# A change to a kernel

A Trainium2 kernel in raw Bass. Each change is traced through the code before it is run; then its result is given, and at the end why.

## The inputs

From the reference program:

~~~python
kernel_name = 'mk_gps_d2_gnn_r16_f355c3'
~~~

The reference program's inputs, by name, type and shape:

~~~text
x: float32 [625, 768]
src: int32 [10000]
dst: int32 [10000]
edge_type_3: int32 [10000]
node_type_3: int32 [625]
L0_gnn_node_emb: float32 [3, 128]
L0_gnn_w_rel1: float32 [3, 896, 896]
L0_gnn_w_root1: float32 [896, 896]
L0_gnn_b1: float32 [896]
L0_gnn_w_rel2: float32 [3, 896, 768]
L0_gnn_w_root2: float32 [896, 768]
L0_gnn_b2: float32 [768]
L0_gnn_w_rel3: float32 [3, 768, 768]
L0_gnn_w_root3: float32 [768, 768]
L0_gnn_b3: float32 [768]
L0_mix_W_qkv: float32 [768, 2304]
L0_mix_b_qkv: float32 [2304]
L0_mix_W_proj: float32 [768, 768]
L0_mix_b_proj: float32 [768]
L0_mix_random_features: float32 [256, 64]
L0_ffn_w_fc: float32 [192, 768]
L0_ffn_b_fc: float32 [192]
L0_ffn_w_proj: float32 [768, 192]
L0_ffn_b_proj: float32 [768]
L0_ffn_alpha_e: float32 [3]
L0_ffn_alpha_r: float32 [3]
L1_gnn_W: float32 [768, 768]
L1_gnn_b: float32 [768]
L1_mix_W_qkv: float32 [768, 2304]
L1_mix_W_proj: float32 [768, 768]
L1_mix_b_proj: float32 [768]
L1_mix_gamma: float32 [768]
L1_mix_beta: float32 [768]
L1_mix_random_features: float32 [256, 64]
L1_ffn_Wg_s: float32 [1, 768, 1536]
L1_ffn_Wu_s: float32 [1, 768, 1536]
L1_ffn_Wd_s: float32 [1, 1536, 768]
L1_ffn_Wg_r: float32 [8, 768, 1536]
L1_ffn_Wu_r: float32 [8, 768, 1536]
L1_ffn_Wd_r: float32 [8, 1536, 768]
L1_ffn_W_router: float32 [768, 8]
L1_ffn_expert_bias: float32 [8]
~~~

## The kernel

This version passes the check below. Parts that the changes do not touch are left out, as marked.

~~~python
from contextlib import ExitStack
import numpy as np
import concourse.bass as bass
from concourse import mybir
F32 = mybir.dt.float32
F32R = mybir.dt.float32r
BF16 = mybir.dt.bfloat16
F16 = mybir.dt.float16
I32 = mybir.dt.int32
U32 = mybir.dt.uint32
ALU = mybir.AluOpType
ACT = mybir.ActivationFunctionType
AX = mybir.AxisListType
P = 128
NODES = 625
TT = (NODES + P - 1) // P
TS = [min(P, NODES - P * t) for t in range(TT)]
ROWS = [(t, 0, P) for t in range(TT - 1)] + [(TT - 1, 0, 112), (TT - 1, 112, TS[TT - 1])]
HN = 314
NT = 2 * HN
D = 768
KD = D // P
EMB = 128
D1 = D + EMB
K1 = D1 // P
EDGES = 10000
EP = 125
ET = EDGES // EP
RELS = 3
# ... lines 30 to 35 left out
HP = 96
# ... lines 37 to 40 left out
RING_SLOTS = 2
def weight_view(w):
    return w.rearrange("(k p) n -> p k n", p=P)
class Ring:
    def __init__(self, k):
        self.raw = k.sb("ring_raw", [P, RING_SLOTS, WE_GNN], F32)
        self.hi = k.sb("ring_hi", [P, RING_SLOTS, WE_GNN], F32R)
        self.lo = k.sb("ring_lo", [P, RING_SLOTS, WE_GNN], F32R)
        self.loaded = [k.lasting_sem(f"ring_loaded{i}") for i in range(RING_SLOTS)]
# ... lines 50 to 52 left out
    def landed(self, g):
        return 16 * sum(self.parts[g % RING_SLOTS:g + 1:RING_SLOTS])
class Stream:
    def __init__(self, ring, chunks):
        self.ring, self.chunks, self.base = ring, chunks, len(ring.parts)
        ring.parts += [len(parts) for _, _, parts in chunks]
        self.freed = {}
        self.next = None
    def split(self, n):
        return self.ring.lo_done, self.base + n + 1
    def views(self, n):
        kt, cols, _ = self.chunks[n]
        slot = (self.base + n) % RING_SLOTS
        return [b[:, slot, 0:kt * cols].rearrange("p (k c) -> p k c", c=cols) for b in (self.ring.hi, self.ring.lo)]
def load_chunk(sp, st, n):
    g, ring = st.base + n, st.ring
    kt, cols, parts = st.chunks[n]
    if g >= RING_SLOTS:
        sp.wait_ge(ring.lo_done, g - RING_SLOTS + 1)
    dst = ring.raw[:, g % RING_SLOTS, 0:kt * cols].rearrange("p (k c) -> p k c", c=cols)
    for c0, c1, src in parts:
        sp.dma_start(dst[:, :, c0:c1], src).then_inc(ring.loaded[g % RING_SLOTS], 16)
# ... lines 75 to 82 stand in the diff
def ring_high(act, st, n):
    if n == len(st.chunks):
        act.wait_ge(*st.freed[n - RING_SLOTS])
        return ring_high(act, st.next, 0)
    if n >= RING_SLOTS:
        act.wait_ge(*st.freed[n - RING_SLOTS])
    g, ring = st.base + n, st.ring
    size = st.chunks[n][0] * st.chunks[n][1]
    act.wait_ge(ring.loaded[g % RING_SLOTS], ring.landed(g))
    act.activation(ring.hi[:, g % RING_SLOTS, 0:size], ring.raw[:, g % RING_SLOTS, 0:size], ACT.Copy).then_inc(ring.hi_done, 1)
def ring_low(dve, st, n):
    if n == len(st.chunks):
        return ring_low(dve, st.next, 0)
    g, ring = st.base + n, st.ring
    size = st.chunks[n][0] * st.chunks[n][1]
    raw, hi, lo = [b[:, g % RING_SLOTS, 0:size] for b in (ring.raw, ring.hi, ring.lo)]
# ... lines 99 to 105 left out
def attend_chunks(w_qkv):
    pw = weight_view(w_qkv)
    chunks = {}
    for c, n in enumerate(V_CHUNK):
        chunks[n] = (KD, 256, [(0, 256, pw[:, :, 2 * D + c * 256:2 * D + (c + 1) * 256])])
    for p, n in enumerate(PAIR_CHUNK):
        chunks[n] = (KD, 256, [(0, P, pw[:, :, p * P:(p + 1) * P]), (P, 2 * P, pw[:, :, D + p * P:D + (p + 1) * P])])
    return [chunks[n] for n in range(len(chunks))]
def square_chunks(w):
    return [one_chunk(w, 256, c * 256) for c in range(D // 256)]
def column_cuts(d_out):
    return [(c, min(256, d_out - c)) for c in range(0, d_out, 256)]
def rgcn_chunks(w_rel, w_root):
    d_in, d_out = w_root.shape
    sides, chunks = (w_rel[0], w_rel[1], w_rel[2], w_root), []
    for c, w in column_cuts(d_out):
        for group in (sides[0:2], sides[2:4]) if w == P else [(m,) for m in sides]:
            chunks.append((d_in // P, w * len(group),
                           [(w * i, w * (i + 1), weight_view(m)[:, :, c:c + w]) for i, m in enumerate(group)]))
    return chunks
def split_product(pe, out, lhs, rhs, first, last):
    for i, (a, b) in enumerate(((0, 0), (0, 1), (1, 0))):
        mm = pe.matmul(out, lhs[a], rhs[b], start=(first and i == 0), stop=(last and i == 2))
    return mm
def split_product_wide(pe, bank_pair, lhs, rhs, first, last):
    for i, (a, b) in enumerate(((0, 0), (0, 1), (1, 0))):
        for h in range(2):
            mm = pe.matmul(bank_pair[:, h, 0:HN], lhs[a], rhs(b, h),
                           start=(first and i == 0), stop=(last and i == 2))
# ... lines 135 to 167 left out
def phase_attend(k, name, second, rf=None):
    FUNC = ACT.Exp if second else ACT.Relu
    KV_SCALE = 1.0 / MF if second else 1.0 / (DH * MF)
    with ExitStack() as ctx:
        k.begin(ctx)
        st = k.streams[name]
# ... lines 174 to 222 left out
        def _(sp):
# ... lines 224 to 226 left out
            stream_loads(sp, st)
# ... lines 228 to 244 left out
        def _(pe):
            def values(c):
                pe.wait_ge(*st.split(V_CHUNK[c]))
                wh = st.views(V_CHUNK[c])
                for t in range(TT):
# ... lines 250 to 252 left out
                    for j in range(KD):
                        mm = split_product(pe, k.banks[i % 2][0:TS[t], 0:256],
# ... lines 255 to 257 left out
            def project_unit(p, u):
# ... lines 259 to 262 left out
                if u == 0:
                    pe.wait_ge(*st.split(n))
# ... lines 265 to 268 left out
                mm = split_product_wide(pe, qk_pair[a], [w[:, j, a * P:(a + 1) * P] for w in st.views(n)],
# ... lines 270 to 365 left out
            for a in range(2):
                mm = pe.transpose(k.banks[7][0:DH, a * P:(a + 1) * P], rfin[:, a, :], k.ident[:])
# ... lines 368 to 380 left out
        def _(act):
# ... lines 382 to 393 left out
            def qk_high(p, a, heads=(0, 1)):
# ... lines 395 to 400 left out
                for hd in heads:
# ... lines 402 to 404 left out
                    else:
                        ins = act.activation(dst, src, ACT.Identity, bias=bq[own(hd), a * PAIRS + p:a * PAIRS + p + 1])
# ... lines 407 to 432 left out
            for p in range(PAIRS):
# ... lines 434 to 484 left out
                if second:
                    if p >= 1:
                        act.wait_ge(s["at_out"], p)
                    for n, hd in enumerate((1, 0)):
                        act.wait_ge(s["at_mm"], 2 * p + n + 1)
                        act.activation(halves(den[own(hd), :]), num_pair(hd)[other(hd), :, 0:HN], ACT.Identity,
                                       bias=tiny[other(hd), 0:1]).then_inc(s["den_f"], 1)
# ... lines 492 to 643 left out
def phase_project(k, name, src, dst, edge_type, node_emb, node_type):
    flat = k.psum[:].rearrange("p b n -> p (b n)")
    with ExitStack() as ctx:
        k.begin(ctx)
        st = k.streams[name]
        at = k.gnn[:, RELS * TT * NT:(RELS * TT + 2 * KD) * NT].rearrange("p (j a n) -> p j a n", j=KD, a=2)
# ... lines 650 to 663 left out
        cuts = np.cumsum([0, RELS * ET, 2 * RELS * ET, ET, RELS * ET, STEPS, SW, NT, NT]).tolist()
# ... lines 665 to 714 left out
        def _(pe):
# ... lines 716 to 725 left out
            for c in range(3):
                pe.wait_ge(*st.split(c))
# ... lines 728 to 754 left out
        def _(act):
            for t in range(KD):
                act.activation(at[:, t, 0, :], at_f[:, t, :], ACT.Copy).then_inc(s["t_hi"], 1)
# ... lines 758 to 781 left out
        def _(dve):
# ... lines 783 to 811 left out
            def type_rows():
                dve.wait_ge(s["own_made"], 1)
                for g in range(1, 4):
                    rows = slice(32 * g, 32 * (g + 1))
                    ins = dve.tensor_scalar(own[rows, :], own[rows, :], -32.0 * g, None, ALU.add)
# ... lines 817 to 857 left out
            for j in range(KD):
                dve.wait_ge(s["t_hi"], j + 1)
                dve.tensor_tensor(at[:, j, 1, :], at_f[:, j, :], at[:, j, 0, :].bitcast(F32), ALU.subtract)\
# ... lines 861 to 899 left out
SW = TT * P
# ... lines 901 to 921 left out
GROUP = 8
# ... lines 923 to 928 left out
def window_pieces(n):
    first, slope = window_line(n // GROUP)
    w0, pieces = first + slope * (n % GROUP), []
# ... lines 932 to 938 left out
def phase_start(k, src, dst, edge_type, b_qkv, b_proj, rf):
    flat = k.psum[:].rearrange("p b n -> p (b n)")
    with ExitStack() as ctx:
# ... lines 942 to 967 left out
        def _(sp):
# ... lines 969 to 972 left out
            load_chunk(sp, k.streams["m0"], 0)
# ... lines 974 to 976 left out
            sp.dma_start(k.out_bias[:], b_proj.partition_broadcast(P)).then_inc(s["small_in"], 16)
            sp.dma_start(k.features_in[:], rf.rearrange("(a p) d -> p a d", p=P)).then_inc(s["small_in"], 16)
            load_chunk(sp, k.streams["m0"], 1)
# ... lines 980 to 983 left out
        def _(pool):
            pool.iota(iota_i[:], [[1, SW]], base=0, channel_multiplier=0).then_inc(s["iota_made"], 1)
            for g in range(ET // GROUP):
                first, slope = window_line(g)
                pool.iota(begin_i[:, g * GROUP:(g + 1) * GROUP], [[slope, GROUP]], base=first, channel_multiplier=0)\
# ... lines 989 to 991 left out
            pool.memset(k.ident[:], 0.0).then_inc(s["consts"], 1)
            pool.wait_ge(s["consts"], 1)
            pool.affine_select(out=k.ident[:], in_=k.ident[:], compare_op=ALU.not_equal, fill=1.0, base=0,
                               pattern=[[-1, P]], channel_multiplier=1).then_inc(s["consts"], 1)
        @block.vector
        def _(dve):
# ... lines 998 to 1003 left out
            def strips(g):
                at = slice(g * GROUP, (g + 1) * GROUP)
                columns = iota[0:EP, 0:WINDOW].rearrange("p (o w) -> p o w", o=1).broadcast_to([EP, GROUP, WINDOW])
                places = within[:, at].rearrange("p (j o) -> p j o", o=1).broadcast_to([EP, GROUP, WINDOW])
                dve.tensor_tensor(dst_hot[:, at, :], columns, places, ALU.is_equal).then_inc(s["strip"], 1)
            def low(i):
                t, j0, j1 = X_TURNS[i]
                dve.wait_ge(s["hi_done"], i + 1)
                at = slice(t * P, t * P + TS[t])
                dve.tensor_tensor(k.xt[:, j0:j1, 1, at], x_turned(j0, j1, TS[t]), k.xt[:, j0:j1, 0, at].bitcast(F32),
# ... lines 1014 to 1059 left out
        def _(act):
            def hot(n):
# ... lines 1062 to 1064 left out
                act.activation(away[:, i % 2, :], iota[0:EP, :], ACT.Abs, bias=minus[:, 0, n:n + 1]).then_inc(s["away"], 1)
                act.wait_ge(s["away"], i + 1)
                act.activation(src_hot[:, n % UNROLL, :], away[:, i % 2, :], ACT.Relu, bias=weight[:, 0, n:n + 1],
# ... lines 1068 to 1091 left out
        def _(pe):
            def turn(i):
# ... lines 1094 to 1099 left out
                for j in range(j0, j1):
                    mm = pe.transpose(k.banks[7][:, (j - j0) * P:(j - j0) * P + TS[t]], xn[0:TS[t], t, j * P:(j + 1) * P],
                                      k.ident[0:TS[t], 0:TS[t]])
# ... lines 1103 to 1108 left out
            for i in range(3):
                mm = pe.transpose(edges_t[:, i, :], edges_r[:, i, :], k.ident[0:ET, 0:ET])
# ... lines 1111 to 1129 left out
STEPS = RELS * ET // RECOUNT
def rgcn_plan(d_out):
    cuts, jobs, chunk_of, y_of, y_jobs = column_cuts(d_out), [], {}, {}, []
    chunks = 0
    for c, (_, w) in enumerate(cuts):
        groups = [(0, 1), (2, 3)] if w == P else [(0,), (1,), (2,), (3,)]
        for group in groups:
            for i, r in enumerate(group):
                chunk_of[c, r] = (chunks, i * w)
            rels = [r for r in group if r < RELS]
            if rels:
                for i, r in enumerate(rels):
                    y_of[c, r] = (len(y_jobs), i * w)
                y_jobs.append((c, rels))
            chunks += 1
        order = (("Y", 0), ("Y", 2), ("G", 0), ("G", 1), ("R", 3), ("G", 2)) if w == P else \
# ... lines 1146 to 1155 stand in the diff
        y = k.sb(f"{name}_y", [P, 2, TT, 2, 256], F32R)
        room = k.a[:].rearrange("p t d -> p (t d)")
        acc = room[:, RELS * NT:(RELS + 2) * NT].rearrange("p (m n) -> p m n", m=2)
        part = room[:, (RELS + 2) * NT:(RELS + 3) * NT]
        b = k.sb(f"{name}_b", [P, mt], F32)
        s = signals(k, name, (
            "small", "chain", "y_mm", "y_hi", "y_lo", "g_mm", "g_read", "h_f", "h_hi", "h_lo",
            "sum_mm", "sum_read", "ew_zero", "ew_mm", "ew_hi", "ew_lo"))
        if layer == 0:
# ... lines 1165 to 1168 left out
        for kind, c, r in jobs:
            if kind != "Y":
                g_at[c, r] = g_count
                g_count += cuts[c][1] // P
        y_read = {}
        for (c, r), (v, _) in y_of.items():
            y_read[v] = max(y_read.get(v, 0), g_at[c, r] + cuts[c][1] // P)
            st.freed[chunk_of[c, r][0]] = (s["y_mm"], TT * (v + 1))
        for c in range(len(cuts)):
            st.freed[chunk_of[c, RELS][0]] = (s["g_mm"], g_at[c, RELS] + cuts[c][1] // P)
        begins, seen = {}, set()
        for job in jobs:
            n = chunk_of[job[1], job[2]][0]
            if job[0] != "G" and n not in seen:
                seen.add(n)
                if layer == 0 and n + 1 < len(st.chunks):
                    begins[job] = n + 1
        ends = {chunk_of[c, r][0]: (kind, c, r) for kind, c, r in jobs if kind != "G"}
        splits = {job: n + RING_SLOTS for n, job in ends.items() if n + RING_SLOTS <= len(st.chunks)}
        block = ctx.enter_context(k.nc.Block())
        def width(c, r):
            return cuts[c][1] * len(y_jobs[y_of[c, r][0]][1])
        @block.sync
        def _(sp):
            sp.dma_start(b[:], bias.rearrange("(m p) -> p m", p=P), allow_slow_non_contiguous=True).then_inc(s["small"], 16)
            stream_loads(sp, st)
        @block.gpsimd
        def _(pool):
            k.clear_last(pool)
            if layer == 0:
# ... lines 1199 to 1206 left out
            if layer == 0:
                pool.wait_ge(k.summed, 16 * RELS)
        @block.tensor
        def _(pe):
# ... lines 1211 to 1218 left out
            def embed_products(n):
                w = st.chunks[n][1]
                pe.wait_ge(*st.split(n))
                if n >= 1:
                    pe.wait_ge(s["ew_lo"], n)
                for a, v in enumerate(st.views(n)):
                    mm = pe.matmul(k.banks[3][0:EMB_ROWS, 0:w], k.emb[:], v[:, KD, :], start=(a == 0), stop=(a == 1))
                mm.then_inc(s["ew_mm"], 1)
            if layer == 0:
# ... lines 1228 to 1230 left out
            for job in jobs:
                kind, c, r = job
                n, off = chunk_of[c, r]
                if kind == "Y":
                    w = width(c, r)
                    pe.wait_ge(*st.split(n))
                    wh = [v[:, :, off:off + w] for v in st.views(n)]
                    for t in range(TT):
# ... lines 1239 to 1245 stand in the diff
                        if layer == 0:
                            pe.wait_ge(s["ew_lo"], n + 1)
                            mm = pe.matmul(k.banks[i % 3][0:TS[t], 0:w], k.kind_rows[0:TYPE_ROWS, t * P:t * P + TS[t]],
                                           ew[0:TYPE_ROWS, n % 2, off:off + w], start=False, stop=True)
                        mm.then_inc(s["y_mm"], 1)
                        if t == EMBED_TILE and job in begins:
                            embed_products(begins[job])
                        if layer == 0 and i == 4:
                            sum_counts(2)
                    continue
                for m in range(cuts[c][1] // P):
# ... lines 1257 to 1260 left out
                    elif layer == 0:
                        pe.wait_ge(s["sum_read"], 2 * RELS)
                    if kind == "G":
                        v, col = y_of[c, r]
                        pe.wait_ge(s["y_lo"], TT * (v + 1))
# ... lines 1266 to 1271 left out
                    else:
                        pe.wait_ge(*st.split(n))
                        cols = slice(off + m * P, off + (m + 1) * P)
                        wh = [v[:, :, cols] for v in st.views(n)]
                        for j in range(full):
                            mm = split_product_wide(pe, pair, [v[:, j, :] for v in wh],
                                                    lambda b_, h: h_in(j)[:, b_, h * HN:(h + 1) * HN], j == 0, j == kt - 1)
                        if layer == 0:
                            pe.wait_ge(s["ew_lo"], n + 1)
                            for h in range(2):
                                mm = pe.matmul(pair[:, h, 0:HN], ew[0:TYPE_ROWS, n % 2, cols],
                                               k.kind_rows[0:TYPE_ROWS, h * HN:(h + 1) * HN], start=False, stop=True)
# ... lines 1284 to 1289 stand in the diff
                w = st.chunks[n][1]
                if n == 0:
                    act.wait_ge(s["ew_zero"], 1)
                if n >= 2:
                    act.wait_ge(*st.freed[n - 2])
                act.wait_ge(s["ew_mm"], n + 1)
                act.activation(ew[0:EMB_ROWS, n % 2, 0:w], k.banks[3][0:EMB_ROWS, 0:w], ACT.Copy).then_inc(s["ew_hi"], 1)
            if layer == 0:
                embed_high(0)
            ring_high(act, st, 1)
            for job in jobs:
# ... lines 1301 to 1315 left out
                if kind == "G" and r == 2:
                    for m in range(cuts[c][1] // P):
                        i = 2 * c + m
                        act.wait_ge(s["h_f"], i + 1)
                        act.activation(h_out(i)[:, 0, :], acc[:, m, :], ACT.Copy).then_inc(s["h_hi"], 1)
        @block.vector
        def _(dve):
            link = Link(dve, s["chain"])
            def inverse(r, h):
# ... lines 1325 to 1331 left out
                link(dve.tensor_tensor(k.inv[:, r, h * HN:(h + 1) * HN], cnt[:], pos[:], ALU.mult))
            def embed_low(n):
                w = st.chunks[n][1]
# ... lines 1335 to 1337 left out
            if layer == 0:
# ... lines 1339 to 1341 left out
            dve.wait_ge(s["small"], 16)
            for job in jobs:
                kind, c, r = job
                if kind == "Y":
                    v, w = y_of[c, r][0], width(c, r)
                    for t in range(TT):
                        i = TT * v + t
                        dve.wait_ge(s["y_hi"], i + 1)
                        dve.tensor_tensor(y[0:TS[t], v % 2, t, 1, 0:w], k.banks[i % 3][0:TS[t], 0:w],
                                          y[0:TS[t], v % 2, t, 0, 0:w].bitcast(F32), ALU.subtract).then_inc(s["y_lo"], 1)
                        if t == EMBED_TILE and job in begins:
                            embed_low(begins[job])
                        if layer == 0 and i in INVERSE_AT:
# ... lines 1355 to 1358 left out
                ms = cuts[c][1] // P
                for m in range(ms):
# ... lines 1361 to 1364 left out
                    if kind == "G" and r == 0:
                        if c > 0:
                            dve.wait_ge(s["h_lo"], 2 * (c - 1) + m + 1)
                        dve.tensor_tensor(halves(sum_), src, halves(k.inv[:, r, :]), ALU.mult).then_inc(s["g_read"], 1)
                        dve.wait_ge(s["g_read"], i + 1)
                    elif kind == "G":
                        dve.tensor_tensor(halves(part), src, halves(k.inv[:, r, :]), ALU.mult).then_inc(s["g_read"], 1)
# ... lines 1372 to 1381 left out
                    if kind == "G" and r == 2:
                        dve.tensor_scalar(sum_, sum_, 0.0, None, ALU.max).then_inc(s["h_f"], 1)
                        if m == ms - 1:
                            for m2 in range(ms):
                                o = 2 * c + m2
                                dve.wait_ge(s["h_hi"], o + 1)
                                dve.tensor_tensor(h_out(o)[:, 1, :], acc[:, m2, :], h_out(o)[:, 0, :].bitcast(F32),
                                                  ALU.subtract).then_inc(s["h_lo"], 1)
def turn_into(pe, k, src, t, banks):
    for j in range(KD):
        mm = pe.transpose(banks[j // 4][:, (j % 4) * P:(j % 4) * P + TS[t]], src[0:TS[t], j * P:(j + 1) * P],
                          k.ident[0:TS[t], 0:TS[t]])
# ... lines 1394 to 1397 left out
        ins = act.activation(k.xt[:, j0:j1, 0, t * P:t * P + TS[t]], src, ACT.Copy)
    return ins
def turned_low(dve, k, t, banks):
    for bank, (j0, j1) in zip(banks, ((0, 4), (4, KD))):
        src = bank[:, 0:(j1 - j0) * P].rearrange("p (j n) -> p j n", n=P)[:, :, 0:TS[t]]
        at = slice(t * P, t * P + TS[t])
        ins = dve.tensor_tensor(k.xt[:, j0:j1, 1, at], src, k.xt[:, j0:j1, 0, at].bitcast(F32), ALU.subtract)
# ... lines 1405 to 1418 left out
GELU_C = float(np.sqrt(2.0 / np.pi))
SPANS = ((0, EMBEDS[0]), (EMBEDS[0], EMBEDS[1]), (EMBEDS[1], EMBEDS[2]))
PREP_AT = 3
PREPS = 7
PARTS = ((0, 3), (3, TT))
# ... lines 1424 to 1430 stand in the diff
    LAST = len(cuts) - 1
    with ExitStack() as ctx:
        k.begin(ctx)
        st = k.streams[name]
        y = k.sb(f"{name}_y", [P, 2, TT, 2, W], F32R)
        acc = k.a[:].rearrange("p t d -> p (t d)")[:, RELS * NT:RELS * NT + TT * W].rearrange("p (t n) -> p t n", n=W)
        b = k.sb(f"{name}_b", [P, D], F32)
        inv_t = k.sb(f"{name}_inv", [P, TT, RELS], F32)
        bn3 = k.sb(f"{name}_bn", [P, TT, len(cuts), 6], F32)
# ... lines 1440 to 1447 left out
        cut = np.cumsum([0, 2 * KD * H_FF, 4 * D, 4 * NT]).tolist()
# ... lines 1449 to 1459 left out
        s = signals(k, name, (
            "small", "chain", "inv_turned", "inv_read", "y_mm", "y_hi", "y_lo", "g_mm", "g_read",
            "ffn_in", "scaled", "w_turned", "w_hi", "w_lo", "row_hi", "edge_set",
            "mv_ready", "root_ready", "shift_made", "xn_ready", "turned", "t_hi", "t_lo",
            "h_mm", "h_f", "g_in", "g_tanh", "h_g", "h_hi", "h_lo", "o_mm", "o_read",
            "mv2_ready", "root2_ready", "shift2_made", "xn2_ready", "turned2", "t2_hi", "t2_lo"))
        jobs = [(kind, c, r) for c in range(len(cuts))
                for kind, r in (("Y", 0), ("Y", 1), ("G", 0), ("Y", 2), ("G", 1), ("R", 3), ("G", 2))]
        body = jobs[:-2]
        y_at = {(c, r): RELS * c + r for c in range(len(cuts)) for r in range(RELS)}
# ... lines 1470 to 1475 left out
        for c in range(len(cuts)):
# ... lines 1477 to 1501 left out
                     half[0:HP, i:i + 1]) for i, c0, c1 in spans]
        @block.sync
        def _(sp):
            sp.dma_start(b[:], bias.partition_broadcast(P)).then_inc(s["small"], 16)
            sp.dma_start(al[:, 0:3], alpha_e.partition_broadcast(P)).then_inc(s["ffn_in"], 16)
# ... lines 1507 to 1516 stand in the diff
        @block.tensor
        def _(pe):
            def turn_weights(n):
                if n == 0:
                    pe.wait_ge(s["ffn_in"], 16 * 6)
                    pe.wait_ge(s["inv_read"], 1)
                else:
                    pe.wait_ge(s["w_lo"], n)
                if n < 3:
                    for jj in range(2):
                        for g in range(2):
                            c0, j = jj * H_FF + g * HP, 2 * n + jj
                            mm = pe.transpose(k.banks[7][:, c0:c0 + HP], fc[:, g, j * P:(j + 1) * P], k.ident[0:HP, 0:HP])
                else:
                    g, side = divmod(n - 3, 2)
                    for i in range(3):
                        mm = pe.transpose(k.banks[7][0:HP, i * P:(i + 1) * P], pr[:, 3 * side + i, g * HP:(g + 1) * HP], k.ident[:])
# ... lines 1534 to 1544 left out
            def root_tile(c, t):
# ... lines 1546 to 1548 left out
                wh = st.views(4 * c + 3)
                for j in range(kt):
                    mm = split_product(pe, g_bank(i)[0:TS[t], 0:W], [h_in(j)[:, a, t * P:t * P + TS[t]] for a in range(2)],
                                       [v[:, j, :] for v in wh], j == 0, j == kt - 1)
                mm.then_inc(s["g_mm"], 1)
            def turn_node(t):
                pe.wait_ge(s["xn_ready"], t + 1)
                if t == 0:
                    pe.wait_ge(s["y_lo"], RELS * len(cuts) * TT)
# ... lines 1558 to 1562 left out
            def hidden(u):
# ... lines 1564 to 1566 left out
                for j in range(KD):
                    mm = split_product(pe, hidden_bank(u)[0:HP, 0:c1 - c0],
# ... lines 1569 to 1571 left out
            def ffn_out(i):
                t, c = divmod(i, 2)
                if i == 0:
                    pe.wait_ge(s["edge_set"], 1)
                    pe.wait_ge(s["h_lo"], 2)
                if i == 6:
                    pe.wait_ge(s["h_lo"], 4)
                if i >= 4:
                    pe.wait_ge(s["o_read"], i - 3)
                for g in range(2):
                    rows = HP + 1 - g
                    mm = split_product(pe, out_bank(i)[0:TS[t], 0:CUT],
                                       [h[0:rows, g, a, t * P:t * P + TS[t]] for a in range(2)],
                                       [w1[0:rows, a, g, c * CUT:(c + 1) * CUT] for a in range(2)], g == 0, g == 1)
                mm.then_inc(s["o_mm"], 1)
            def turn_out(t):
                pe.wait_ge(s["xn2_ready"], t + 1)
# ... lines 1589 to 1599 stand in the diff
                    wh = st.views(4 * c + r)
                    for t in range(TT):
# ... lines 1602 to 1608 stand in the diff
                        mm.then_inc(s["y_mm"], 1)
                elif kind == "G":
                    pe.wait_ge(s["y_lo"], TT * (y_at[c, r] + 1))
                    for t in range(TT):
                        message_tile(c, r, t)
                else:
# ... lines 1615 to 1620 stand in the diff
            for t in range(3):
                root_tile(LAST, t)
            pe.wait_ge(s["y_lo"], TT * (y_at[LAST, 2] + 1))
            for t in range(3):
                message_tile(LAST, 2, t)
# ... lines 1626 to 1642 left out
        def _(act):
# ... lines 1644 to 1650 left out
            def root(n):
                t0, t1 = PARTS[n]
                act.wait_ge(s["mv_ready"], t1)
                act.activation(k.root[:, t0:t1], k.mv[:, t0:t1, 1], ACT.Sqrt, bias=eps[:, 0:1]).then_inc(s["root_ready"], 1)
            def normal(n):
                t0, t1 = PARTS[n]
                act.wait_ge(s["shift_made"], n + 1)
                for t in range(t0, t1):
# ... lines 1659 to 1661 left out
                    act.activation(xn(t)[0:ts, :], k.x[0:ts, t, :], ACT.Identity, bias=k.shift[0:ts, t:t + 1],
# ... lines 1663 to 1666 left out
            def hidden_in(u):
# ... lines 1668 to 1670 left out
                act.activation(sq[u], src, ACT.Square, bias=bf[:, g:g + 1]).then_inc(s["h_f"], 1)
                act.activation(hf[u], src, ACT.Identity, bias=bf[:, g:g + 1]).then_inc(s["h_f"], 1)
# ... lines 1673 to 1680 left out
            def root2(n):
                t0, t1 = PARTS[n]
                act.wait_ge(s["mv2_ready"], t1)
                act.activation(k.root[:, t0:t1], k.mv[:, t0:t1, 1], ACT.Sqrt, bias=eps[:, 0:1]).then_inc(s["root2_ready"], 1)
            def normal2(n):
                t0, t1 = PARTS[n]
                act.wait_ge(s["shift2_made"], n + 1)
                for t in range(t0, t1):
                    ts = TS[t]
                    act.activation(k.a[0:ts, t, :], k.x[0:ts, t, :], ACT.Identity, bias=k.shift[0:ts, t:t + 1],
# ... lines 1691 to 1695 left out
            for n, (kind, c, r) in enumerate(body):
# ... lines 1697 to 1704 left out
                if kind != "G" and 4 * c + r + RING_SLOTS <= len(st.chunks):
                    ring_high(act, st, 4 * c + r + RING_SLOTS)
# ... lines 1707 to 1739 left out
        def _(dve):
# ... lines 1741 to 1774 left out
            def message_sum(c, r, t):
# ... lines 1776 to 1778 left out
                dve.scalar_tensor_tensor(sum_, g_bank(i)[0:ts, 0:W], inv_t[0:ts, t, r:r + 1],
# ... lines 1780 to 1807 left out
            def hidden_low(u):
                c0, c1, g = UNITS_H[u]
                dve.wait_ge(s["h_hi"], u + 1)
                dve.tensor_tensor(h[0:HP, g, 1, c0:c1], hf[u], h[0:HP, g, 0, c0:c1].bitcast(F32), ALU.subtract)\
                    .then_inc(s["h_lo"], 1)
# ... lines 1813 to 1822 left out
                link(ins)
                dve.bn_aggr(k.mv[0:ts, t, :], k.bn[0:ts, t, :, :].rearrange("p h s -> p (h s)")).then_inc(s["mv2_ready"], 1)
            def scale2(n):
                dve.wait_ge(s["mv2_ready"], PARTS[n][1])
                inverse_root(dve, link, k, *PARTS[n], s["root2_ready"], n + 1).then_inc(s["shift2_made"], 1)
# ... lines 1828 to 1840 stand in the diff
                    for t in range(TT):
                        i = TT * v + t
                        dve.wait_ge(s["y_hi"], i + 1)
                        dve.tensor_tensor(y[0:TS[t], v % 2, t, 1, :], y_bank(i)[0:TS[t], 0:W],
                                          y[0:TS[t], v % 2, t, 0, :].bitcast(F32), ALU.subtract).then_inc(s["y_lo"], 1)
# ... lines 1846 to 1848 left out
                else:
                    for t in range(TT):
                        ins = message_sum(c, r, t)
                    if r == 2:
                        link(ins)
                        for t in range(TT):
                            ins = cut_stats(c, t)
# ... lines 1856 to 1861 stand in the diff
                    weights_low(n - PREP_AT)
                if n == PREP_AT + PREPS:
                    edge_rows()
            for t in range(3):
                root_sum(LAST, t)
# ... lines 1867 to 1900 left out
def gnn_block(k, I):
    with ExitStack() as ctx:
# ... lines 1903 to 1909 left out
        k.inv = k.a[:].rearrange("p t d -> p (t d)")[:, 0:RELS * NT].rearrange("p (r n) -> p r n", r=RELS)
        k.total_dram = k.nc.dram_tensor("count_total_dram", (P, TT * NT), F32).ap()
        k.kind_rows = k.sb("types_sb", [P, NT], F32R)
        k.emb = k.sb("emb_sb", [P, EMB_ROWS], F32R)
        phase_project(k, "p0", I["src"], I["dst"], I["edge_type_3"], I["L0_gnn_node_emb"], I["node_type_3"])
        hb = k.gnn[:, RELS * TT * NT:].rearrange("p (j a n) -> p j a n", j=K1, a=2)
# ... lines 1916 to 1924 stand in the diff
def phase_mix_out(k, name, b_proj, gamma, beta, x_src, bias, router, shared):
    UNITS = 3 * TT
    BANKS = 6
    with ExitStack() as ctx:
        k.begin(ctx)
        st = k.streams[name]
        room = k.sb(f"{name}_room", [P, 2 * TT * D], F32R)
        at = room[:, 0:KD * 2 * NT].rearrange("p (j a n) -> p j a n", j=KD, a=2)
# ... lines 1933 to 1937 left out
        rows = k.sb(f"{name}_rows", [P, 4, D], F32)
        bp, gm, bt, bg = [rows[:, i, :] for i in range(4)]
# ... lines 1940 to 1946 left out
        s = signals(k, name, (
            "rows_loaded", "x_loaded", "total_loaded", "chain", "shift_made", "t_hi", "t_lo", "xn_made", "u_mm", "proj_out",
            "looped", "adj_made", "deg_mm", "deg_ready", "deg_root", "dinv_made", "var_ready", "root_ready", "normed",
            "y_hi", "y_lo", "o_mm", "o_read", "router_in", "router_hi", "eps_set", "mv3_ready", "root3_ready", "shift3_made",
# ... lines 1951 to 1960 left out
        def _(sp):
            for t, r0, r1 in ROWS:
                sp.dma_start(k.x[r0:r1, t, :], x_src[t * P + r0:t * P + r1, :]).then_inc(s["x_loaded"], 16)
            for i, row in enumerate((b_proj, gamma, beta, bias)):
                sp.dma_start(rows[:, i, :], row.partition_broadcast(P)).then_inc(s["rows_loaded"], 16)
            load_chunk(sp, st, 2)
# ... lines 1967 to 1970 left out
            for n in range(3, 6):
                load_chunk(sp, st, n)
# ... lines 1973 to 1983 left out
        def _(pe):
            def bank_free(u):
                v = u - BANKS
                if v >= UNITS:
                    pe.wait_ge(s["y_lo"], v - UNITS + 1)
                elif v >= 0:
                    pe.wait_ge(s["proj_out"], v + 1)
            for u in range(2 * UNITS):
                n, t = divmod(u, TT)
                if t == 0:
                    pe.wait_ge(*st.split(n))
                wh = st.views(n)
                bank_free(u)
                src = at if u < UNITS else k.xt
                for j in range(KD):
                    if u == 0:
                        pe.wait_ge(s["t_lo"], j + 1)
                    mm = split_product(pe, unit_bank(u)[0:TS[t], 0:256],
# ... lines 2002 to 2012 left out
            pe.wait_ge(s["y_lo"], UNITS)
# ... lines 2014 to 2029 left out
        def _(act):
            def root(n):
                t0, t1 = PARTS[n]
                act.wait_ge(s["mv3_ready"], t1)
                act.activation(k.root[:, t0:t1], k.mv[:, t0:t1, 1], ACT.Sqrt, bias=eps[:, 0:1]).then_inc(s["root3_ready"], 1)
            def normal(n):
                t0, t1 = PARTS[n]
                act.wait_ge(s["shift3_made"], n + 1)
                for t in range(t0, t1):
                    ts = TS[t]
                    act.activation(y_sb[0:ts, t, :], k.x[0:ts, t, :], ACT.Identity, bias=k.shift[0:ts, t:t + 1],
# ... lines 2041 to 2044 left out
            for j in range(KD):
                act.activation(at[:, j, 0, :], at_f[:, j, :], ACT.Copy).then_inc(s["t_hi"], 1)
# ... lines 2047 to 2049 left out
            for t in range(TT):
                act.activation(y_sb[0:TS[t], t, :], k.x[0:TS[t], t, :], ACT.Identity, bias=shift[0:TS[t], t:t + 1],
# ... lines 2052 to 2062 left out
            for i in range(UNITS):
# ... lines 2064 to 2072 left out
                if ROOT_AT + 1 <= i < ROOT_AT + 1 + TT:
# ... lines 2074 to 2076 left out
                    act.activation(y_sb[0:TS[t], t, :], y_sb[0:TS[t], t, :], ACT.Identity, bias=shift[0:TS[t], t:t + 1],
# ... lines 2078 to 2088 left out
        def _(dve):
# ... lines 2090 to 2114 left out
            def y_low(i):
# ... lines 2116 to 2118 left out
                dve.scalar_tensor_tensor(y[0:TS[t], t, 1, cols], unit_bank(UNITS + i)[0:TS[t], 0:256], dinv[0:TS[t], t:t + 1],
                                         y[0:TS[t], t, 0, cols].bitcast(F32), ALU.mult, ALU.subtract).then_inc(s["y_lo"], 1)
# ... lines 2121 to 2143 left out
            for j in range(KD):
                dve.wait_ge(s["t_hi"], j + 1)
                dve.tensor_tensor(at[:, j, 1, :], at_f[:, j, :], at[:, j, 0, :].bitcast(F32), ALU.subtract)\
# ... lines 2147 to 2154 left out
            for i in range(UNITS):
# ... lines 2156 to 2161 left out
                if i == LOOPS_AT:
                    dve.wait_ge(s["total_loaded"], 16)
                    for t in range(TT):
                        ts = TS[t]
                        ins = dve.tensor_tensor(total[0:ts, t, t * P:t * P + ts], total[0:ts, t, t * P:t * P + ts],
                                                k.ident[0:ts, 0:ts], ALU.add)
# ... lines 2168 to 2229 left out
def phase_router_shared(k, name, wg, wu, wd, routed):
# ... lines 2231 to 2233 left out
    with ExitStack() as ctx:
# ... lines 2235 to 2262 left out
        before = k.sb(f"{name}_before", [P, 2, EXPERTS + 1], F32)
# ... lines 2264 to 2270 left out
        at = k.sb(f"{name}_at", [P, TT, 2], F32)
# ... lines 2272 to 2340 left out
        def _(pe):
            def views(i):
                return [w[:, i % SPL, :].rearrange("p (k c) -> p k c", c=GC) for w in (whi, wlo)]
# ... lines 2344 to 2389 left out
            def down(c):
                pe.wait_ge(s["lo_done"], 5 + c)
                wh = views(4 + c)
                for t in range(TT):
# ... lines 2394 to 2398 left out
                    for f in range(FT):
                        if i == 0:
                            pe.wait_ge(s["h_lo"], f + 1)
# ... lines 2402 to 2443 left out
        def _(act):
# ... lines 2445 to 2447 left out
            act.activation(halves(turned[:]), logit_pair[:, :, 0:HN], ACT.Identity, bias=k.router_b[:, 0:1]).then_inc(s["logits_out"], 1)
# ... lines 2449 to 2476 left out
        def _(dve):
# ... lines 2478 to 2602 left out
            def low(f):
                dve.wait_ge(s["h_hi"], f + 1)
                dve.tensor_tensor(ht[:, f, 1, :], hf[:, f % 2, :], ht[:, f, 0, :].bitcast(F32),
                                  ALU.subtract).then_inc(s["h_lo"], 1)
# ... lines 2607 to 2618 left out
            for f in range(FT):
                pair_ready(dve, f, 1)
                dve.wait_ge(s["silu"], f + 1)
                if f >= 2:
                    dve.wait_ge(s["h_lo"], f - 1)
# ... lines 2624 to 2676 left out
def phase_routed_experts(k, name, routed, shared):
    with ExitStack() as ctx:
# ... lines 2679 to 3006 left out
        def _(pe):
# ... lines 3008 to 3094 left out
            def widen_double(j, i):
# ... lines 3096 to 3107 left out
                for q in range(KD // 2):
                    rows = xs[:, 3 * (part % 2) + q, :, :]
# ... lines 3110 to 3112 left out
            def narrow_double(j, i):
# ... lines 3114 to 3122 left out
                for half in range(2):
                    cols = slice(half * DC, (half + 1) * DC)
                    for q in range(2):
                        rows = hts[:, 2 * n + q, :, :]
# ... lines 3127 to 3165 left out
def phase_shared_last(k, name, wg, wu, wd, out):
    SPL = 3
    CH = 6
    with ExitStack() as ctx:
# ... lines 3170 to 3172 left out
        after, between = RING * CH_ELEMS + SPL * WE_MOE, SPL * WE_MOE
# ... lines 3174 to 3215 left out
        def _(pe):
            def views(i):
                return [w[:, i % SPL, :].rearrange("p (k c) -> p k c", c=GC) for w in (whi, wlo)]
# ... lines 3219 to 3232 left out
            def down():
                for c in range(2):
                    wait_low(pe, 4 + c)
                    wh = views(4 + c)
                    for t in range(TT):
# ... lines 3238 to 3242 left out
                        for f in range(FT):
                            if i == 0:
                                pe.wait_ge(s["h_lo"], f + 1)
# ... lines 3246 to 3286 left out
        def _(dve):
# ... lines 3288 to 3293 left out
            for f in range(FT):
                pair_ready(dve, f, 1)
                dve.wait_ge(s["silu"], f + 1)
                if f >= 2:
                    dve.wait_ge(s["h_lo"], f - 1)
# ... lines 3299 to 3301 left out
                dve.tensor_tensor(ht[f][:, 1, :], hf[:, f % 2, :], ht[f][:, 0, :].bitcast(F32),
                                  ALU.subtract).then_inc(s["h_lo"], 1)
# ... lines 3304 to 3370 left out
        k.banks = [psum[:, b, :] for b in range(8)]
# ... lines 3372 to 3375 left out
        k.ident = k.sb("ident", [P, P], F32)
# ... lines 3377 to 3402 left out
        for st, after in zip(in_order, in_order[1:]):
# ... lines 3404 to 3439 left out
~~~

## The check

Each version is built for the chip and then run in the instruction-level simulator with its race detector on. The run must end, and the outputs must be finite and agree with the reference within bounds. A version can fail by a data race, a semaphore race, a deadlock, NaN or inf, wrong values, a read of memory that it has not written, or a refusal by the build. The simulator fills memory that was never written with NaN and refuses most reads of bytes that still belong to an earlier tile. The race detector takes semaphore waits and drains, with what follows from them, as order. Queue order serves between TensorE's matmuls and transposes, except in the row-tile case below; on another engine it does not order a compute instruction's write after an earlier compute instruction's read, whatever the distance. It also counts as data races, when nothing orders them, two engines on one PSUM bank and 32-partition quadrant, reads included; two matmuls from different row tiles of one tiling mode into one bank and quadrant; and two Pool instructions in which different Q7 cores both read or both write the same 16 partitions, the cores being counted from each operand's start partition. A wait on an engine's compute instruction covers its earlier compute instructions. Most reads of SBUF or PSUM bytes last written under another tensor's name are refused, padding included.

## Change 1, to the kernel above

~~~diff
--- before.py
+++ after.py
@@ -75,8 +75,8 @@
 def preload(sp, st):
     for n in range(RING_SLOTS):
         load_chunk(sp, st, n)
-def stream_loads(sp, st):
-    for n in range(RING_SLOTS, len(st.chunks)):
+def stream_loads(sp, st, first=RING_SLOTS):
+    for n in range(first, len(st.chunks)):
         load_chunk(sp, st, n)
     if st.next:
         preload(sp, st.next)
@@ -1146,10 +1146,19 @@
             (("Y", 0), ("Y", 1), ("G", 0), ("Y", 2), ("G", 1), ("R", 3), ("G", 2))
         jobs += [(kind, c, r) for kind, r in order]
     return cuts, jobs, chunk_of, y_of, y_jobs
-def phase_rgcn(k, name, h_in, h_out, d_in, d_out, bias, layer):
+LEAD_TILES = 3
+def lead_products(pe, k, st, rows, ready):
+    pe.wait_ge(*st.split(0))
+    w = st.views(0)
+    for t in range(LEAD_TILES):
+        for j in range(ready):
+            split_product(pe, k.banks[t][0:TS[t], 0:256], [rows(j)[:, a, t * P:t * P + TS[t]] for a in range(2)],
+                          [v[:, j, :] for v in w], j == 0, False)
+def phase_rgcn(k, name, h_in, h_out, d_in, d_out, bias, layer, led=0):
     kt, mt = d_in // P, d_out // P
     full = KD if layer == 0 else kt
     cuts, jobs, chunk_of, y_of, y_jobs = rgcn_plan(d_out)
+    ready = 2 * (len(cuts) - 1)
     with ExitStack() as ctx:
         k.begin(ctx)
         st = k.streams[name]
@@ -1239,7 +1248,7 @@
                         i = TT * y_of[c, r][0] + t
                         if i >= 3:
                             pe.wait_ge(s["y_lo"], i - 2)
-                        for j in range(full):
+                        for j in range(led if i < LEAD_TILES else 0, full):
                             mm = split_product(pe, k.banks[i % 3][0:TS[t], 0:w],
                                                [h_in(j)[:, a, t * P:t * P + TS[t]] for a in range(2)],
                                                [v[:, j, :] for v in wh], j == 0, j == kt - 1)
@@ -1284,6 +1293,9 @@
                     mm.then_inc(s["g_mm"], 1)
                     if kind == "R" and m == 0 and job in begins:
                         embed_products(begins[job])
+            pe.wait_ge(s["y_lo"], TT * len(y_jobs))
+            pe.wait_ge(s["h_lo"], ready)
+            lead_products(pe, k, st.next, h_out, ready)
         @block.scalar
         def _(act):
             def embed_high(n):
@@ -1424,7 +1436,7 @@
 CUT = 3 * P
 UNITS_H = ((0, CUT, 0), (0, CUT, 1), (CUT, NT, 0), (CUT, NT, 1))
 LAST_ROWS = [("R", 0), ("R", 1), ("R", 2), ("G", 0), ("G", 1), ("G", 2), ("R", 3), ("R", 4), ("G", 3), ("G", 4)]
-def phase_last_layer_ffn(k, name, h_in, bias, w_fc, b_fc, w_proj, b_proj, alpha_e, alpha_r):
+def phase_last_layer_ffn(k, name, h_in, bias, w_fc, b_fc, w_proj, b_proj, alpha_e, alpha_r, led):
     kt = KD
     cuts = column_cuts(D)
     W = 256
@@ -1507,10 +1519,11 @@
             sp.dma_start(al[:, 3:6], alpha_r.partition_broadcast(P)).then_inc(s["ffn_in"], 16)
             sp.dma_start(pr[:], w_proj.rearrange("(k p) h -> p k h", p=P)).then_inc(s["ffn_in"], 16)
             sp.dma_start(bf[:], b_fc.rearrange("(g p) -> p g", p=HP), allow_slow_non_contiguous=True).then_inc(s["ffn_in"], 16)
+            load_chunk(sp, st, RING_SLOTS)
             sp.wait_ge(s["inv_read"], 1)
             sp.dma_start(bp[HP:HP + 1, :], b_proj.rearrange("(o d) -> o d", o=1)).then_inc(s["ffn_in"], 16)
             sp.dma_start(fc, w_fc.rearrange("(g p) d -> p g d", p=HP)).then_inc(s["ffn_in"], 16)
-            stream_loads(sp, st)
+            stream_loads(sp, st, RING_SLOTS + 1)
         @block.gpsimd
         def _(pool):
             k.clear_last(pool)
@@ -1589,11 +1602,12 @@
                 if t >= 2:
                     pe.wait_ge(s["t2_lo"], t - 1)
                 turn_into(pe, k, k.a[:, t, :], t, turn2_banks(t)).then_inc(s["turned2"], 1)
-            for t in range(TT):
-                for r in range(RELS):
-                    at = RELS * t + r
-                    mm = pe.transpose(k.banks[7][0:TS[t], at:at + 1], k.inv[0:1, r, t * P:t * P + TS[t]], k.ident[0:1, 0:1])
-            mm.then_inc(s["inv_turned"], 1)
+            def turn_inverses():
+                for t in range(TT):
+                    for r in range(RELS):
+                        at = RELS * t + r
+                        mm = pe.transpose(k.banks[7][0:TS[t], at:at + 1], k.inv[0:1, r, t * P:t * P + TS[t]], k.ident[0:1, 0:1])
+                mm.then_inc(s["inv_turned"], 1)
             for n, (kind, c, r) in enumerate(body):
                 if kind == "Y":
                     pe.wait_ge(*st.split(4 * c + r))
@@ -1602,7 +1616,7 @@
                         i = TT * y_at[c, r] + t
                         if i >= 3:
                             pe.wait_ge(s["y_lo"], i - 2)
-                        for j in range(kt):
+                        for j in range(led if i < LEAD_TILES else 0, kt):
                             mm = split_product(pe, y_bank(i)[0:TS[t], 0:W],
                                                [h_in(j)[:, a, t * P:t * P + TS[t]] for a in range(2)],
                                                [v[:, j, :] for v in wh], j == 0, j == kt - 1)
@@ -1615,6 +1629,8 @@
                     pe.wait_ge(*st.split(4 * c + 3))
                     for t in range(TT):
                         root_tile(c, t)
+                if n == 0:
+                    turn_inverses()
                 if PREP_AT <= n < PREP_AT + PREPS:
                     turn_weights(n - PREP_AT)
             pe.wait_ge(*st.split(4 * LAST + 3))
@@ -1828,13 +1844,14 @@
             def low2(t):
                 dve.wait_ge(s["t2_hi"], t + 1)
                 turned_low(dve, k, t, turn2_banks(t)).then_inc(s["t2_lo"], 1)
+            def read_inverses():
+                dve.wait_ge(s["inv_turned"], 1)
+                for t in range(TT):
+                    ins = dve.tensor_copy(inv_t[0:TS[t], t, :], k.banks[7][0:TS[t], RELS * t:RELS * (t + 1)])
+                ins.then_inc(s["inv_read"], 1)
+                dve.wait_ge(s["inv_read"], 1)
+                dve.wait_ge(s["small"], 16)
             ring_low(dve, st, 1)
-            dve.wait_ge(s["inv_turned"], 1)
-            for t in range(TT):
-                ins = dve.tensor_copy(inv_t[0:TS[t], t, :], k.banks[7][0:TS[t], RELS * t:RELS * (t + 1)])
-            ins.then_inc(s["inv_read"], 1)
-            dve.wait_ge(s["inv_read"], 1)
-            dve.wait_ge(s["small"], 16)
             for n, (kind, c, r) in enumerate(body):
                 if kind == "Y":
                     v = y_at[c, r]
@@ -1856,6 +1873,8 @@
                         link(ins)
                 if kind != "G" and 4 * c + r + RING_SLOTS <= len(st.chunks):
                     ring_low(dve, st, 4 * c + r + RING_SLOTS)
+                if n == 0:
+                    read_inverses()
                 if n == PREP_AT - 1:
                     coefficients()
                 if PREP_AT <= n < PREP_AT + PREPS:
@@ -1916,9 +1935,9 @@
         first = lambda j: k.xt[:, j, :, :]
         second = lambda j: hb[:, j, :, :]
         phase_rgcn(k, "g1", first, second, D1, D1, I["L0_gnn_b1"], 0)
-        phase_rgcn(k, "g2", second, first, D1, D, I["L0_gnn_b2"], 1)
+        phase_rgcn(k, "g2", second, first, D1, D, I["L0_gnn_b2"], 1, led=D // P)
         phase_last_layer_ffn(k, "g3", first, I["L0_gnn_b3"], I["L0_ffn_w_fc"], I["L0_ffn_b_fc"], I["L0_ffn_w_proj"],
-                             I["L0_ffn_b_proj"], I["L0_ffn_alpha_e"], I["L0_ffn_alpha_r"])
+                             I["L0_ffn_b_proj"], I["L0_ffn_alpha_e"], I["L0_ffn_alpha_r"], 2 * (len(column_cuts(D)) - 1))
 DEGREES_AT = 8
 LOOPS_AT = 6
 ROOT_AT = TT + 1
~~~

### Trace

1. Hunks in order.
- `stream_loads` gains `first=RING_SLOTS`. It touches ring raw slots and `ring.loaded`.
- `LEAD_TILES = 3` and `lead_products` are added: PE writes `k.banks[0..2]` and reads hi/lo of the next stream's chunk 0 and `rows(j)`. `phase_rgcn` gains `led=0` and `ready`.
- The rgcn Y loop starts j at `led` for i < 3.
- At the end of the rgcn PE program: waits on `y_lo` and `h_lo`, then the lead matmuls.
- `phase_last_layer_ffn` gains `led`.
- Its SP program loads chunk 2 before the `inv_read` wait, and the rest start at 3.
- PE: the inverse transposes into bank 7 become `turn_inverses`.
- g3's Y loop starts at `led` for i < 3.
- `turn_inverses()` runs after body item 0.
- DVE: the inverse copies and the `inv_read`/`small` waits become `read_inverses`, called after item 0.
- Calls: g2 gets `led=6`, g3 gets `2*(3-1)=4`.

2. Do the j ranges join up? In g1 d_out = 896, so the cuts are 256, 256, 256, 128. `len(cuts)=4` and `ready=6`, so g1 leads j = 0..5. g2 has `led = 768//128 = 6` and `full = kt = 7`, so tiles 0..2 run j = 6 only. In g2 the cuts are 3 and `ready=4`, so j = 0..3 are led. g3 has led 4 and kt 6, leaving j = 4, 5. No j is skipped or doubled. g1 itself has `led=0`.

3. Flags. The lead passes `first = (j == 0)` and `last = False`. Its first matmul has start, clearing the written bits of its bank, and the other 17 (g1) or 11 (g2) accumulate. The continuation has j = 6 or 4, so `j == 0` is false and it accumulates. The Trainium skill (PSUM) states that a matmul without `first_mm` adds where the bit is set, and that bits and data persist. Each of banks 0, 1, 2 holds one open group only, and the output shape `[0:TS[t], 0:256]` is the same in both halves. The sum keeps its order too.

4. Is the weight operand the same? For g2, `chunk_of[0,0]=(0,0)`, since the first cut is 256 wide and each group has one relation. `width` is 256, so `v[:, :, 0:256]` equals `st.views(0)`. `y_of[0,0]=(0,0)`, so i = t. For g3 the code reads `st.views(4*c+r)` = views(0), and `y_at[0,0]=0`. lhs slices match: g1's `h_out` is `second`, which is g2's `h_in`; g2's `h_out` is `first`, which is g3's `h_in`.

5. Is the next chunk 0 split inside the earlier phase, or would PE wait for ever? g1 has 3*4+2 = 14 chunks. `splits` admits n + 2 <= 14, so the end of chunk 12 triggers split 14, which `ring_high`/`ring_low` turn into `st.next` chunk 0. Chunk 12 ends at ("Y",3,0), and its `freed` is `y_mm` at TT*(v+1) = 5*10 = 50, met by PE before the lead. The load is `preload(sp, st.next)`, waiting on `lo_done` of chunk 12, already split earlier. In g2 (12 chunks) chunk 10 is Y(2,2), `freed` at y_mm 45. The lead sits after all jobs and makes no increment, so none of those waits depends on it. No cycle.

6. Could the lead overwrite Y tiles still being read? Banks 0..2 are Y's, `k.banks[i % 3]`. The new wait is `y_lo >= TT*len(y_jobs)`: g1 has 3*3+2 = 11 jobs, 55 increments; g2 has 9, 45. DVE makes exactly one `y_lo` per tile, after waiting `y_hi`, so both ACT's and DVE's reads of banks 0..2 are finished. Embed products use bank 3. The G/R pair definition is left out; pair operations on PE precede the lead in queue order, and DVE still reads the last pairs. Y and G are already interleaved in this phase with separate waits, with Y on 0..2, so pairs sharing those banks would clash with `i >= 3` waits that only cover `y_lo`.

7. Are `h_out(0..ready-1)` complete? DVE's `h_lo` increments come at the end of each cut: 2, 4, 6, then 7 in g1. The wait for 6 covers tiles 0..5, and each low half follows `h_hi >= o+1`, so the ACT half is covered too. Afterwards DVE/ACT write only tile 6. In g2 the wait is 4, and tiles 4, 5 are still being written: disjoint. The waits are on monotone counts from one engine, so no other increment can meet them.

8. Across the phase boundary: does anything write banks 0..2 or the ring slot before Y0 continues? g2's printed PE prelude is guarded by `layer == 0`. In g3 the inverse transposes use bank 7 and now follow Y0. The definition of `y_bank` is left out; the rotation of three is visible in `if i >= 3: wait y_lo, i - 2`, and the continuation needs it to be banks 0..2. Nothing printed says otherwise. Chunk 0's hi/lo slot is rewritten only by `ring_high(2)`, after `freed[0]`, y_mm 5, and by `ring_low(2)` behind it; y_mm 5 is a later PE increment and so covers the lead's reads.

9. Completion of the lead: it has no increment. The reader of bank 0 waits on `y_mm`, which is attached to the last matmul of the tile on PE; matmuls complete in program order, as the Trainium skill (TensorE) states. Closed by `mm.then_inc(s["y_mm"], 1)`.

10. g3 ordering with inverses moved. Could it deadlock? SP: four or so small loads, then `load_chunk(sp, st, 2)`, which waits `lo_done >= base+1`, already met in g2. DVE: `ring_low(1)`, Y0 lows, `ring_low(2)`, then `read_inverses`. `ring_low(2)` needs ACT's `ring_high(2)`, which needs chunk 2 landed and y_mm 5. Had the load stayed behind `inv_read`, this would be a cycle: DVE waits for chunk 2, SP waits for `inv_read`. The moved load breaks exactly that. PE: i = 3, 4 wait y_lo 1, 2, then `turn_inverses` has no wait. Then `inv_read` fires, and SP loads bp, fc and chunk 3 onward. Chunk 3 needs `lo_done >= base+2`, from `ring_low(1)`. Of the ring's chunks, PE at n = 1 reads chunk 1 only. No cycle in the printed lines. ACT's prelude is left out.

11. Is `k.inv` intact at the later transpose? It is `k.a[0 : 3*NT]`; `acc` starts at `RELS*NT`. bp and fc loads are held behind `inv_read`. Message sums start at n = 2, after `read_inverses` on DVE, which also waits on its own copies with `dve.wait_ge(s["inv_read"], 1)` and on `small` before bias use. Chunk 2 goes to ring raw, a separate tensor.

12. Bank 7 afterward: `turn_weights(0)` at n = 3 waits `inv_read`. If `g_bank` uses bank 7 at n = 2, PE has by then waited `y_lo` 7 (i = 9), an increment DVE makes after reading bank 7. `ffn_in` still totals six DMAs: al twice, pr, bf, bp, fc, matching `16 * 6`. Chunk 2's increment goes to `ring.loaded`, in the same chunk order, so `landed(g)` stands.

13. Weighing. The riskiest new access is PE writing banks 0..2 at the end of a phase. `pe.wait_ge(s["y_lo"], TT * len(y_jobs))` orders it after every reader, the `h_lo` wait covers its `h_out` operands, and `pe.wait_ge(*st.split(0))` its weights. The other risk, a cycle through `inv_read`, closes by the early `load_chunk(sp, st, RING_SLOTS)`. What remains is the hidden `y_bank` and the ACT prelude. The forecast is a pass.

Verdict before the run: it passes the check (chance of passing: 88 in 100).

### Result

The version passed the check. It also gave the right result on a Trainium2 chip.

## Why change 1 passed

A near version deadlocked:

~~~text
DeadlockException: Deadlock detected!
simulate(): machine quiescent with 52 timeline(s) still parked — deadlock:
  core 0 I-10576: parked on SemWait { wait: SyncWait { sync_type: semaphore, id: 222, ant_name: Some("ring_loaded0"), wait_mode: sem_ge_imm, wait_value: Some(416), wait_reg: None }, receive_overhead_ns: 8 }
  core 0 I-10812: parked on SemWait { wait: SyncWait { sync_type: semaphore, id: 224, ant_name: Some("ring_hi_done"), wait_mode: sem_ge_imm, wait_value: Some(41), wait_reg: None }, receive_overhead_ns: 7 }
[cut]
~~~

From that version to this one:

~~~diff
--- before.py
+++ after.py
@@ -76,6 +76,6 @@
     for n in range(RING_SLOTS):
         load_chunk(sp, st, n)
-def stream_loads(sp, st):
-    for n in range(RING_SLOTS, len(st.chunks)):
+def stream_loads(sp, st, first=RING_SLOTS):
+    for n in range(first, len(st.chunks)):
         load_chunk(sp, st, n)
     if st.next:
@@ -1520,8 +1520,9 @@
             sp.dma_start(pr[:], w_proj.rearrange("(k p) h -> p k h", p=P)).then_inc(s["ffn_in"], 16)
             sp.dma_start(bf[:], b_fc.rearrange("(g p) -> p g", p=HP), allow_slow_non_contiguous=True).then_inc(s["ffn_in"], 16)
+            load_chunk(sp, st, RING_SLOTS)
             sp.wait_ge(s["inv_read"], 1)
             sp.dma_start(bp[HP:HP + 1, :], b_proj.rearrange("(o d) -> o d", o=1)).then_inc(s["ffn_in"], 16)
             sp.dma_start(fc, w_fc.rearrange("(g p) d -> p g d", p=HP)).then_inc(s["ffn_in"], 16)
-            stream_loads(sp, st)
+            stream_loads(sp, st, RING_SLOTS + 1)
         @block.gpsimd
         def _(pool):
~~~

The easiest place to break is the start of `phase_last_layer_ffn`. `read_inverses()` now runs on DVE after item 0, and in that item DVE first calls `ring_low(dve, st, 4 * c + r + RING_SLOTS)`, which is chunk 2. That split needs ACT's `ring_high`, which waits until chunk 2 has landed. In the near version SP loaded chunk 2 only in `stream_loads(sp, st)`, behind `sp.wait_ge(s["inv_read"], 1)`. `inv_read` comes from DVE's copies, so SP, ACT and DVE waited in a ring.

The message fits. One wait is on `ring_loaded0` for 416, likely ACT in `ring_high`. The other is on `ring_hi_done` for 41, likely DVE. The 41st split is g = 40, an even slot, hence `ring_loaded0`. That it is g3's chunk 2 is likely, since the stream's base is not printed.

`load_chunk(sp, st, RING_SLOTS)` before the `inv_read` wait cuts the ring. Its own wait, `lo_done` at base + 1, is met by chunk 0, split in g2. `stream_loads(sp, st, RING_SLOTS + 1)` avoids a second load. The rule comes from the code.

The early products hold through the `y_lo` wait for 55 or 45, the `h_lo` wait for 6 or 4, and `start` only at j = 0. A PSUM skill page gives the accumulate rule.

The trace in hindsight. The forecast was right. Step 10 decided it: it named the cycle that the near version met, before its message was given. One false count there: "four or so small loads" before chunk 2; the code issues five (`b`, `al` twice, `pr`, `bf`), which changes nothing. The counts 55 and 45, 50 and 45, 17 and 11, y_lo 7 and the six `ffn_in` DMAs recount correctly. Step 6 inferred the pair banks and step 8 the definition of `y_bank` from left-out lines; step 10 left the ACT prelude open. The pass settles all three for the simulator, and the chip run also gave the right result.

To carry over. When work that signals a semaphore is moved behind a ring split on one engine, check that the load feeding that split is not issued behind a wait for the same semaphore. When products start a phase early, check reader waits, operand waits and the single `start`.
